# A change to a kernel

A Trainium2 kernel in raw Bass. Each change is traced through the code before it is run; then its result is given, and at the end why.

## The inputs

From the reference program:

~~~python
kernel_name = 'mk_dlrm_tower_d1_rec_r8_c673d0'
~~~

The reference program's inputs, by name, type and shape:

~~~text
dense_ctx: float32 [1024, 16]
ids: int32 [1024, 32]
tbl_0: float32 [1250, 64]
tbl_1: float32 [125000, 64]
tbl_2: float32 [1000, 64]
tbl_3: float32 [1000, 64]
tbl_4: float32 [1250, 64]
tbl_5: float32 [1000, 64]
tbl_6: float32 [1250, 64]
tbl_7: float32 [1000, 64]
tbl_8: float32 [1250, 64]
tbl_9: float32 [1250, 64]
tbl_10: float32 [1250, 64]
tbl_11: float32 [12500, 64]
tbl_12: float32 [125000, 64]
tbl_13: float32 [1250, 64]
tbl_14: float32 [1250, 64]
tbl_15: float32 [1000, 64]
tbl_16: float32 [12500, 64]
tbl_17: float32 [1250, 64]
tbl_18: float32 [1250, 64]
tbl_19: float32 [125000, 64]
tbl_20: float32 [1000, 64]
tbl_21: float32 [1250, 64]
tbl_22: float32 [1000, 64]
tbl_23: float32 [12500, 64]
tbl_24: float32 [1000, 64]
tbl_25: float32 [1000, 64]
tbl_26: float32 [1250, 64]
tbl_27: float32 [1250, 64]
tbl_28: float32 [12500, 64]
tbl_29: float32 [1000, 64]
tbl_30: float32 [1000, 64]
tbl_31: float32 [12500, 64]
W_top1: float32 [208, 512]
b_top1: float32 [512]
W_top2: float32 [512, 256]
b_top2: float32 [256]
W_top3: float32 [256, 1]
L0_rec_W0: float32 [128, 1024]
L0_rec_b0: float32 [128]
L0_rec_W1: float32 [128, 2048]
L0_rec_b1: float32 [128]
~~~

## The kernel

This version passes the check below.

~~~python
import numpy as np
import concourse.bass as bass
import concourse.mybir as mybir
from contextlib import ExitStack
def cin_tower_program(nc, ids, ident, select, w0_fwd, w0_rev, w0_far, w1, b0, b1, dense, wt1a, wt1b, bt1, wt2, bt2,
                      wt3, tables, y):
    fp32 = mybir.dt.float32
    fp32r = mybir.dt.float32r
    bf16 = mybir.dt.bfloat16
    ALU = mybir.AluOpType
    ACT = mybir.ActivationFunctionType
    AX = mybir.AxisListType
    P = 128
    Q = 32
    F = len(tables)
    D = tables[0].shape[1]
    B = y.shape[0]
    G = B // P
    ND = 4
    N = ND * P
    BPG = D // ND
    T = G * BPG
    NR = F // 4
    RT = NR + 1
    CHUNKS = [(0, 2), (2, 4), (4, 6), (6, 8), (8, 9)]
    NC = len(CHUNKS)
    Z0 = NR // 2
    Z1 = 2 * NR
    ZH = Z1 // 2
    WAY_MADE = [("split", 0), ("whole", 2), ("whole", 4), ("low", 0), ("whole", 6)]
    WAY_TAKEN = [2, 4, 6, 0]
    SPLIT = [k for kind, k in WAY_MADE if kind == "split"]
    NSH = len(SPLIT)
    NSP = 2 * NSH
    NH = ZH // 2 - NSH
    ZT = Z0 // 2 + 2 * NH
    NZ = 4
    NS = 2
    PARTS = 3
    PF = PARTS * F
    SPLITS = 4
    DS = D // SPLITS
    BPS = DS // ND
    HID = 64
    J1 = wt1a.shape[1] // P
    J2 = wt2.shape[2] // P
    GATHERED = 16 * F
    with ExitStack() as ctx:
        def sb(name, shape, dt=fp32):
            return ctx.enter_context(nc.sbuf_tensor(name, shape, dt))
        def sem(name):
            return ctx.enter_context(nc.semaphore(name))
        ids_sb = sb("ids_sb", [P, G * F], mybir.dt.int32)
        ident_sb = sb("ident_sb", [P, P], bf16)
        select_sb = sb("select_sb", [PF, RT, P], bf16)
        w0_sb = sb("w0_sb", [P, Z0, P])
        w0r_sb = sb("w0r_sb", [P, Z0, P])
        w0m_sb = sb("w0m_sb", [3 * Q, P])
        w0m_high = sb("w0m_high", [3 * Q, P], fp32r)
        w0m_stack = sb("w0m_stack", [3 * Q, P], fp32r)
        w1_sb = sb("w1_sb", [P, Z1, P])
        b0_sb = sb("b0_sb", [P, 1])
        b1_sb = sb("b1_sb", [P, 1])
        wt1a_sb = sb("wt1a_sb", [P, J1 * P])
        wt1b_sb = sb("wt1b_sb", [P, J1 * P])
        bt1_sb = sb("bt1_sb", [P, J1])
        wt2_sb = sb("wt2_sb", [P, J1, J2 * P])
        bt2_sb = sb("bt2_sb", [P, J2])
        wt3_sb = sb("wt3_sb", [P, J2])
        emb = sb("emb", [P, F, D])
        rest = sb("rest", [P, DS, F])
        parts = sb("parts", [P, 2, D, PF], bf16)
        stage = sb("stage", [P, 2, ND, PF], bf16)
        turned_x = sb("turned_x", [PF, 2, N], bf16)
        feat = sb("feat", [P, 2, RT, N])
        prod = sb("prod", [P, NZ, 2, N])
        full = sb("full", [P, NS, 2, N])
        high = sb("high", [P, NS, 2, N], fp32r)
        low = sb("low", [P, NS, 2, N], fp32r)
        far = sb("far", [Q, 2, N])
        far_stack = sb("far_stack", [3 * Q, 2, N], fp32r)
        w1_high = sb("w1_high", [P, NSP, 2, P], fp32r)
        w1_low = sb("w1_low", [P, NSP, 2, P], fp32r)
        hid = sb("hid", [P, 2, 2, N])
        rel0 = sb("rel0", [P, 2, N])
        rel1 = sb("rel1", [P, 2, N])
        acc0 = sb("acc0", [P, G * N])
        acc1 = sb("acc1", [P, G * N])
        emb_flat = emb[:, :, :].rearrange("p f d -> p (f d)")
        top_a = emb_flat[:, 0:B]
        top_b = emb_flat[:, B:2 * B]
        feat_flat = feat[:, :, :, :].rearrange("p a r n -> p (a r n)")
        h1 = feat_flat[:, 0:J1 * B].rearrange("p (j b) -> p j b", b=B)
        h2 = feat_flat[:, J1 * B:(J1 + J2) * B].rearrange("p (j b) -> p j b", b=B)
        y_sb = feat_flat[0:1, (J1 + J2) * B:(J1 + J2 + 1) * B]
        turn = [ctx.enter_context(nc.psum_tensor(f"turn{i}", [P, 2 * N], fp32)) for i in range(2)]
        turn_x = ctx.enter_context(nc.psum_tensor("turn_x", [P, N], fp32))
        out0 = ctx.enter_context(nc.psum_tensor("out0", [P, N], fp32))
        out1 = [ctx.enter_context(nc.psum_tensor(f"out1_{i}", [P, N], fp32)) for i in range(2)]
        banks = [turn[0][:, 0:N], turn[0][:, N:2 * N], turn[1][:, 0:N], turn[1][:, N:2 * N],
                 turn_x[:, :], out0[:, :], out1[0][:, :], out1[1][:, :]]
        ids_loaded = sem("ids_loaded")
        gathered = sem("gathered")
        split_step = sem("split_step")
        split = sem("split")
        ident_loaded = sem("ident_loaded")
        w0_loaded = sem("w0_loaded")
        w0_summed = sem("w0_summed")
        w0m_rounded = sem("w0m_rounded")
        w0m_split = sem("w0m_split")
        w1_loaded = sem("w1_loaded")
        bias_loaded = sem("bias_loaded")
        top_loaded = sem("top_loaded")
        acc_cleared = sem("acc_cleared")
        staged = sem("staged")
        x_turned = sem("x_turned")
        x_copied = sem("x_copied")
        selected = sem("selected")
        feat_ready = sem("feat_ready")
        prod_ready = sem("prod_ready")
        prod_used = sem("prod_used")
        full_ready = sem("full_ready")
        high_ready = sem("high_ready")
        low_ready = sem("low_ready")
        split_used = sem("split_used")
        far_ready = sem("far_ready")
        far_rounded = sem("far_rounded")
        far_split = sem("far_split")
        far_used = sem("far_used")
        w1_rounded = sem("w1_rounded")
        w1_split = sem("w1_split")
        hid_ready = sem("hid_ready")
        rel0_ready = sem("rel0_ready")
        rel1_ready = sem("rel1_ready")
        pooled0 = sem("pooled0")
        pooled1 = sem("pooled1")
        folded = sem("folded")
        top_sum = sem("top_sum")
        top_act = sem("top_act")
        stored = sem("stored")
        def wait(eng, semaphore, value):
            if not isinstance(value, int) or value > 0:
                eng.wait_ge(semaphore, value)
        def products_before(t):
            return Z0 // 2 + ZT * t
        def steps(eng, step):
            step(0, 0)
            step(1, 1)
            with eng.Fori(1, T // 2 - 2) as pair:
                step(pair * 2, 0)
                step(pair * 2 + 1, 1)
            for t in range(T - 4, T):
                step(t, t % 2)
        def is_last(t):
            return isinstance(t, int) and t == T - 1
        block = ctx.enter_context(nc.Block())
        @block.sync
        def _(sp):
            sp.dma_start(ids_sb[:, :], ids).then_inc(ids_loaded, 16)
            sp.dma_start(ident_sb[:, :], ident).then_inc(ident_loaded, 16)
            sp.dma_start(select_sb[:, :, :], select).then_inc(ident_loaded, 16)
            sp.dma_start(w0_sb[:, :, :], w0_fwd).then_inc(w0_loaded, 16)
            sp.dma_start(w0r_sb[:, :, :], w0_rev).then_inc(w0_loaded, 16)
            sp.dma_start(w0m_sb[:, :], w0_far).then_inc(w0_loaded, 16)
            sp.dma_start(b0_sb[:, :], b0).then_inc(bias_loaded, 16)
            sp.dma_start(b1_sb[:, :], b1).then_inc(bias_loaded, 16)
            sp.dma_start(w1_sb[:, :, :], w1).then_inc(w1_loaded, 16)
            sp.dma_start(wt1a_sb[:, :], wt1a).then_inc(top_loaded, 16)
            sp.dma_start(wt1b_sb[:, :], wt1b).then_inc(top_loaded, 16)
            sp.dma_start(bt1_sb[:, :], bt1).then_inc(top_loaded, 16)
            sp.dma_start(wt2_sb[:, :, :], wt2).then_inc(top_loaded, 16)
            sp.dma_start(bt2_sb[:, :], bt2).then_inc(top_loaded, 16)
            sp.dma_start(wt3_sb[:, :], wt3).then_inc(top_loaded, 16)
            sp.wait_ge(split, SPLITS * G)
            sp.dma_start(top_a[0:HID, :], dense).then_inc(top_loaded, 16)
            sp.wait_ge(top_act, 2 * J1 + 2 * J2 + 2)
            sp.dma_start(y.rearrange("b a -> a b"), y_sb).then_inc(stored, 16)
            sp.wait_ge(stored, 16)
        @block.gpsimd
        def _(pool):
            def gather(g):
                for f in range(F):
                    nc.gpsimd.indirect_dma_start(
                        emb[:, f, :], None, tables[f],
                        bass.IndirectOffsetOnAxis(ap=ids_sb[:, g * F + f:g * F + f + 1], axis=0))\
                        .then_inc(gathered, 16)
            def split_rows(g):
                pool.wait_ge(gathered, GATHERED * (g + 1))
                if g >= 2:
                    pool.wait_ge(staged, BPG * (g - 1))
                for h in range(SPLITS):
                    n = 3 * (g * SPLITS + h)
                    x = emb[:, :, h * DS:(h + 1) * DS].rearrange("p f d -> p d f")
                    p0, p1, p2 = (parts[:, g % 2, h * DS:(h + 1) * DS, F * i:F * i + F] for i in range(PARTS))
                    nc.gpsimd.tensor_copy(p0, x).then_inc(split_step, 1)
                    pool.wait_ge(split_step, n + 1)
                    if g + h > 0:
                        pool.wait_ge(split, g * SPLITS + h)
                    nc.gpsimd.tensor_tensor(rest[:, :, :], x, p0, op=ALU.subtract).then_inc(split_step, 1)
                    pool.wait_ge(split_step, n + 2)
                    nc.gpsimd.tensor_copy(p1, rest[:, :, :]).then_inc(split_step, 1)
                    pool.wait_ge(split_step, n + 3)
                    nc.gpsimd.tensor_tensor(p2, rest[:, :, :], p1, op=ALU.subtract).then_inc(split, 1)
            pool.wait_ge(ids_loaded, 16)
            for g in range(G):
                if g >= 1:
                    pool.wait_ge(split, SPLITS * g)
                gather(g)
                if g == 0:
                    nc.gpsimd.memset(acc0[:, :], 0.0).then_inc(acc_cleared, 1)
                    nc.gpsimd.memset(acc1[:, :], 0.0).then_inc(acc_cleared, 1)
                split_rows(g)
        @block.scalar
        def _(act):
            def stage_block(t, par):
                wait(act, split, t // BPS + 1)
                wait(act, x_turned, t - 1)
                src = bass.AP(parts, (t & (2 * BPG - 1)) * (ND * PF), [[2 * D * PF, P], [1, ND * PF]])
                nc.scalar.activation(stage[:, par, :, :].rearrange("p d s -> p (d s)"), src, ACT.Copy)\
                    .then_inc(staged, 1)
            def copy_x(t, par):
                wait(act, x_turned, t + 1)
                wait(act, selected, NC * (t - 1))
                nc.scalar.activation(turned_x[:, par, :], turn_x[0:PF, :], ACT.Copy).then_inc(x_copied, 1)
            def copy_chunk(t, par, c):
                lo, hi = CHUNKS[c]
                n = (NC * par + c) % 2
                wait(act, selected, NC * t + c + 1)
                nc.scalar.activation(feat[:, par, lo:hi, :],
                                     turn[n][:, 0:(hi - lo) * N].rearrange("p (r n) -> p r n", n=N),
                                     ACT.Copy).then_inc(feat_ready, 1)
            def round_pair(t, way, i):
                m = NSP * t + NSH * way + i
                at = (NSH * way + i) % NS
                wait(act, full_ready, m + 1)
                wait(act, split_used, m - NS + 1)
                nc.scalar.activation(high[:, at, :, :], full[:, at, :, :], ACT.Copy).then_inc(high_ready, 1)
            def round_far(t, par):
                wait(act, far_ready, t + 1)
                wait(act, far_used, t - 1)
                for q in (0, 2):
                    nc.scalar.activation(far_stack[Q * q:Q * q + Q, par, :], far[:, par, :], ACT.Copy)\
                        .then_inc(far_rounded, 1)
            def relu0(t, par):
                wait(act, far_used, t + 1)
                for q in (0, 2):
                    last = nc.scalar.activation(hid[Q * q:Q * q + HID, par, 0, :], out0[0:HID, :],
                                                ACT.Relu, bias=b0_sb[0:HID, :])
                last.then_inc(hid_ready, 1)
                for q in range(4):
                    h = (q + 1) % 2
                    last = nc.scalar.activation(hid[Q * q:Q * q + Q, par, 1, :], out0[Q * h:Q * h + Q, :],
                                                ACT.Relu, bias=b0_sb[Q * h:Q * h + Q, :])
                last.then_inc(hid_ready, 1)
                wait(act, pooled0, t - 1)
                nc.scalar.activation(rel0[HID:P, par, :], out0[HID:P, :], ACT.Relu,
                                     bias=b0_sb[HID:P, :]).then_inc(rel0_ready, 1)
            def relu1(t, par):
                wait(act, split_used, NSP * (t + 1))
                wait(act, pooled1, t - 1)
                nc.scalar.activation(rel1[:, par, :], out1[par][:, :], ACT.Relu,
                                     bias=b1_sb[:, :]).then_inc(rel1_ready, 1)
            stage_block(0, 0)
            stage_block(1, 1)
            copy_x(0, 0)
            copy_x(1, 1)
            for c in range(NC):
                copy_chunk(0, 0, c)
            stage_block(2, 0)
            act.wait_ge(w0_loaded, 48)
            nc.scalar.activation(w0m_high[:, :], w0m_sb[:, :], ACT.Copy).then_inc(w0m_rounded, 1)
            nc.scalar.activation(w0m_stack[0:2 * Q, :], w0m_sb[0:2 * Q, :], ACT.Copy).then_inc(w0m_rounded, 1)
            round_far(0, 0)
            act.wait_ge(w1_loaded, 16)
            for way in range(2):
                for i, k in enumerate(SPLIT):
                    k += way * ZH
                    nc.scalar.activation(w1_high[:, way * NSH + i, :, :], w1_sb[:, k:k + 2, :], ACT.Copy)\
                        .then_inc(w1_rounded, 1)
            act.wait_ge(bias_loaded, 32)
            relu0(0, 0)
            round_pair(0, 0, 0)
            def step(t, par):
                more = not is_last(t)
                if more:
                    wait(act, prod_ready, products_before(t))
                    copy_chunk(t + 1, 1 - par, 0)
                    copy_chunk(t + 1, 1 - par, 1)
                if more:
                    copy_chunk(t + 1, 1 - par, 2)
                if not (isinstance(t, int) and t == 0):
                    relu1(t - 1, 1 - par)
                if more:
                    copy_chunk(t + 1, 1 - par, 3)
                    round_far(t + 1, 1 - par)
                    copy_chunk(t + 1, 1 - par, 4)
                for i in range(NSH):
                    round_pair(t, 1, i)
                if more:
                    relu0(t + 1, 1 - par)
                if not (isinstance(t, int) and t >= T - 2):
                    copy_x(t + 2, par)
                if more:
                    round_pair(t + 1, 0, 0)
                if not (isinstance(t, int) and t >= T - 3):
                    stage_block(t + 3, 1 - par)
            steps(act, step)
            relu1(T - 1, 1)
            act.wait_ge(top_loaded, 16 * 7)
            for half in range(2):
                for j in range(J1):
                    act.wait_ge(top_sum, half * J1 + j + 1)
                    nc.scalar.activation(h1[:, j, half * N:half * N + N], banks[half * J1 + j], ACT.Relu,
                                         bias=bt1_sb[:, j:j + 1]).then_inc(top_act, 1)
            for half in range(2):
                for j in range(J2):
                    act.wait_ge(top_sum, 2 * J1 + half * J2 + j + 1)
                    nc.scalar.activation(h2[:, j, half * N:half * N + N], banks[half * J2 + j], ACT.Relu,
                                         bias=bt2_sb[:, j:j + 1]).then_inc(top_act, 1)
            for half in range(2):
                act.wait_ge(top_sum, 2 * J1 + 2 * J2 + half + 1)
                nc.scalar.activation(y_sb[:, half * N:half * N + N], banks[4 + half][0:1, :], ACT.Copy)\
                    .then_inc(top_act, 1)
        @block.vector
        def _(dve):
            def next_pair(n, at):
                wait(dve, prod_used, n - NZ + 1)
                return prod[:, at % NZ, :, :]
            def twice(tile):
                return bass.AP(tile.tensor, tile.offset, [tile.ap[0], [0, 2], [1, N]])
            def products0(t, par, n, at):
                features = feat[:, par, 0, :]
                for k in range(0, Z0, 2):
                    wait(dve, feat_ready, NC * t + (k + 2) // 2 + 1)
                    z = next_pair(n + k // 2, at + k // 2)
                    nc.vector.tensor_tensor(z, twice(features), feat[:, par, 1 + k:3 + k, :], op=ALU.mult)\
                        .then_inc(prod_ready, 1)
                wait(dve, feat_ready, NC * t + (1 + Z0) // 2 + 1)
                wait(dve, far_split, t - 1)
                nc.vector.tensor_tensor(far[:, par, :], feat[0:Q, par, 0, :], feat[0:Q, par, 1 + Z0, :],
                                        op=ALU.mult).then_inc(far_ready, 1)
            def split_far(t, par):
                wait(dve, far_rounded, 2 * (t + 1))
                wait(dve, far_used, t - 1)
                nc.vector.tensor_tensor(far_stack[Q:2 * Q, par, :], far[:, par, :],
                                        far_stack[0:Q, par, :].bitcast(fp32), op=ALU.subtract)\
                    .then_inc(far_split, 1)
            def products1(t, par, way, n, at):
                wait(dve, hid_ready, 2 * t + way + 1)
                if way == 0:
                    wait(dve, feat_ready, NC * (t + 1))
                hidden = hid[:, par, way, :]
                for kind, k in WAY_MADE:
                    partners = feat[:, par, 1 + k:3 + k, :]
                    if kind == "whole":
                        z = next_pair(n, at)
                        nc.vector.tensor_tensor(z, twice(hidden), partners, op=ALU.mult).then_inc(prod_ready, 1)
                        n, at = n + 1, at + 1
                        continue
                    i = SPLIT.index(k)
                    m = NSP * t + NSH * way + i
                    slot = (NSH * way + i) % NS
                    if kind == "split":
                        wait(dve, low_ready, m - NS + 1)
                        nc.vector.tensor_tensor(full[:, slot, :, :], twice(hidden), partners, op=ALU.mult)\
                            .then_inc(full_ready, 1)
                    else:
                        wait(dve, high_ready, m + 1)
                        wait(dve, split_used, m - NS + 1)
                        nc.vector.tensor_tensor(low[:, slot, :, :], full[:, slot, :, :],
                                                high[:, slot, :, :].bitcast(fp32), op=ALU.subtract)\
                            .then_inc(low_ready, 1)
            def pool0(t, par):
                wait(dve, rel0_ready, t + 1)
                wait(dve, pooled0, t)
                a = acc0[HID:P, bass.ds((t // BPG) * N, N)]
                nc.vector.tensor_tensor(a, a, rel0[HID:P, par, :], op=ALU.add).then_inc(pooled0, 1)
            def pool1(t, par):
                wait(dve, rel1_ready, t + 1)
                wait(dve, pooled1, t)
                a = acc1[:, bass.ds((t // BPG) * N, N)]
                nc.vector.tensor_tensor(a, a, rel1[:, par, :], op=ALU.add).then_inc(pooled1, 1)
            dve.wait_ge(w0_loaded, 48)
            nc.vector.tensor_tensor(w0_sb[:, :, :], w0_sb[:, :, :], w0r_sb[:, :, :], op=ALU.add)\
                .then_inc(w0_summed, 1)
            products0(0, 0, 0, 0)
            dve.wait_ge(w0m_rounded, 2)
            nc.vector.tensor_tensor(w0m_stack[2 * Q:3 * Q, :], w0m_sb[2 * Q:3 * Q, :],
                                    w0m_high[2 * Q:3 * Q, :].bitcast(fp32), op=ALU.subtract)\
                .then_inc(w0m_split, 1)
            split_far(0, 0)
            for way in range(2):
                for i, k in enumerate(SPLIT):
                    j = way * NSH + i
                    dve.wait_ge(w1_rounded, j + 1)
                    k += way * ZH
                    nc.vector.tensor_tensor(w1_low[:, j, :, :], w1_sb[:, k:k + 2, :],
                                            w1_high[:, j, :, :].bitcast(fp32), op=ALU.subtract)\
                        .then_inc(w1_split, 1)
            dve.wait_ge(acc_cleared, 2)
            def step(t, par):
                n = products_before(t)
                at = products_before(par)
                products1(t, par, 0, n, at)
                pool0(t, par)
                n, at = n + NH, at + NH
                if not is_last(t):
                    products0(t + 1, 1 - par, n, at)
                    n, at = n + Z0 // 2, at + Z0 // 2
                if not (isinstance(t, int) and t == 0):
                    pool1(t - 1, 1 - par)
                if not is_last(t):
                    split_far(t + 1, 1 - par)
                products1(t, par, 1, n, at)
            steps(dve, step)
            pool1(T - 1, 1)
            dve.wait_ge(top_loaded, 16 * 7)
            dve.wait_ge(pooled0, T)
            dve.wait_ge(pooled1, T)
            HG = G // 2
            for half in range(2):
                cols = slice(half * HG * N, (half + 1) * HG * N)
                for acc, top, lo in ((acc0, top_a, HID), (acc1, top_b, 0)):
                    nc.vector.tensor_reduce(
                        top[lo:P, half * N:half * N + N].rearrange("p (g b) -> p g b", b=P),
                        acc[lo:P, cols].rearrange("p (g d b) -> p g b d", d=ND, b=P),
                        axis=AX.X, op=ALU.add).then_inc(folded, 1)
        @block.tensor
        def _(pe):
            def turn_parts(t, par):
                wait(pe, staged, t + 1)
                wait(pe, x_copied, t)
                for d in range(ND):
                    last = nc.tensor.matmul(turn_x[0:PF, d * P:d * P + P], stage[:, par, d, :], ident_sb[:, :],
                                            start=True, stop=True)
                last.then_inc(x_turned, 1)
            def select_chunk(t, par, c):
                lo, hi = CHUNKS[c]
                n = (NC * par + c) % 2
                if c == 0:
                    wait(pe, x_copied, t + 1)
                wait(pe, feat_ready, NC * t + c - 1)
                for r in range(lo, hi):
                    last = nc.tensor.matmul(turn[n][:, (r - lo) * N:(r - lo) * N + N], select_sb[:, r, :],
                                            turned_x[:, par, :], start=True, stop=True)
                last.then_inc(selected, 1)
            def layer0(t, par, n, at):
                wait(pe, rel0_ready, t)
                for k in range(Z0):
                    wait(pe, prod_ready, n + k // 2 + 1)
                    last = nc.tensor.matmul(out0[:, :], w0_sb[:, k, :], prod[:, (at + k // 2) % NZ, k % 2, :],
                                            start=(k == 0), stop=False)
                    if k % 2:
                        last.then_inc(prod_used, 1)
                wait(pe, far_rounded, 2 * (t + 1))
                wait(pe, far_split, t + 1)
                nc.tensor.matmul(out0[:, :], w0m_stack[:, :], far_stack[:, par, :], start=False, stop=True)\
                    .then_inc(far_used, 1)
            def layer1(t, par, way, n, at):
                if way == 0:
                    wait(pe, rel1_ready, t - 1)
                for turn_no, k in enumerate(WAY_TAKEN):
                    for half in range(2):
                        c = 2 * turn_no + half
                        if way == 0 and c < NC and not is_last(t):
                            select_chunk(t + 1, 1 - par, c)
                        start = way == 0 and c == 0
                        stop = way == 1 and c == ZH - 1
                        if k not in SPLIT:
                            wait(pe, prod_ready, n + 1)
                            last = nc.tensor.matmul(out1[par][:, :], w1_sb[:, way * ZH + k + half, :],
                                                    prod[:, at % NZ, half, :], start=start, stop=stop)
                            if half:
                                last.then_inc(prod_used, 1)
                                n, at = n + 1, at + 1
                            continue
                        j = NSH * way + SPLIT.index(k)
                        m, slot = NSP * t + j, j % NS
                        wait(pe, high_ready, m + 1)
                        nc.tensor.matmul(out1[par][:, :], w1_high[:, j, half, :], high[:, slot, half, :],
                                         start=start, stop=False)
                        nc.tensor.matmul(out1[par][:, :], w1_low[:, j, half, :], high[:, slot, half, :],
                                         start=False, stop=False)
                        wait(pe, low_ready, m + 1)
                        last = nc.tensor.matmul(out1[par][:, :], w1_high[:, j, half, :], low[:, slot, half, :],
                                                start=False, stop=stop)
                        if half:
                            last.then_inc(split_used, 1)
            pe.wait_ge(ident_loaded, 32)
            turn_parts(0, 0)
            turn_parts(1, 1)
            for c in range(NC):
                select_chunk(0, 0, c)
            pe.wait_ge(w0_summed, 1)
            pe.wait_ge(w0m_split, 1)
            layer0(0, 0, 0, 0)
            pe.wait_ge(w1_loaded, 16)
            pe.wait_ge(w1_split, NSP)
            def step(t, par):
                n = products_before(t)
                at = products_before(par)
                layer1(t, par, 0, n, at)
                n, at = n + NH, at + NH
                if not is_last(t):
                    layer0(t + 1, 1 - par, n, at)
                    n, at = n + Z0 // 2, at + Z0 // 2
                if not (isinstance(t, int) and t >= T - 2):
                    turn_parts(t + 2, par)
                layer1(t, par, 1, n, at)
            steps(pe, step)
            pe.wait_ge(top_loaded, 16 * 7)
            pe.wait_ge(rel1_ready, T)
            for half in range(2):
                cols = slice(half * N, half * N + N)
                pe.wait_ge(folded, 2 * half + 2)
                for j in range(J1):
                    bank = banks[half * J1 + j]
                    nc.tensor.matmul(bank, wt1a_sb[:, j * P:j * P + P], top_a[:, cols], start=True, stop=False)
                    nc.tensor.matmul(bank, wt1b_sb[:, j * P:j * P + P], top_b[:, cols], start=False, stop=True)\
                        .then_inc(top_sum, 1)
            for half in range(2):
                cols = slice(half * N, half * N + N)
                pe.wait_ge(top_act, (half + 1) * J1)
                for j in range(J2):
                    for i in range(J1):
                        last = nc.tensor.matmul(banks[half * J2 + j], wt2_sb[:, i, j * P:j * P + P], h1[:, i, cols],
                                                start=(i == 0), stop=(i == J1 - 1))
                    last.then_inc(top_sum, 1)
            for half in range(2):
                cols = slice(half * N, half * N + N)
                pe.wait_ge(top_act, 2 * J1 + (half + 1) * J2)
                for i in range(J2):
                    last = nc.tensor.matmul(banks[4 + half][0:1, :], wt3_sb[:, i:i + 1], h2[:, i, cols],
                                            start=(i == 0), stop=(i == J2 - 1))
                last.then_inc(top_sum, 1)
def kernel(**inputs):
    import concourse.bacc as _bacc
    from ml_dtypes import bfloat16 as bf16
    from concourse.bass_utils import run_bass_kernel_spmd as _run
    P, F = 128, 32
    x = {k: np.asarray(v) for k, v in inputs.items()}
    B = x["ids"].shape[0]
    G = B // P
    f = np.arange(F)
    def partner(k, q):
        return (f + 4 * k + q) % F
    select = np.zeros((3, F, 9, P), bf16)
    for q in range(4):
        select[:, f, 0, F * q + f] = 1
        for k in range(8):
            select[:, partner(k, q), 1 + k, F * q + f] = 1
    select = select.reshape(3 * F, 9, P)
    w0 = x["L0_rec_W0"].reshape(P, F, F)
    fwd = np.zeros((P, 4, P), np.float32)
    rev = np.zeros((P, 4, P), np.float32)
    far = np.concatenate([w0[:, f, partner(4, 0)].T] * 3)
    w1s = x["L0_rec_W1"].reshape(P, 2, F, F)
    w1 = np.zeros((P, 16, P), np.float32)
    for q in range(4):
        rows = slice(F * q, F * q + F)
        for k in range(8):
            if k < 4:
                fwd[rows, k, :] = w0[:, f, partner(k, q)].T
            if k < 4 and k + q > 0:
                rev[rows, k, :] = w0[:, partner(k, q), f].T
            for way in range(2):
                w1[rows, way * 8 + k, :] = w1s[:, (q + way) % 2, f, partner(k, q)].T
    wt1 = x["W_top1"]
    nd = x["dense_ctx"].shape[1]
    wt1a = np.zeros((P, wt1.shape[1]), np.float32)
    wt1a[0:nd] = wt1[192:192 + nd]
    wt1a[64:128] = wt1[0:64]
    dense = np.zeros((64, B), np.float32)
    dense[0:nd] = x["dense_ctx"].T
    arrays = {
        "ids": x["ids"].reshape(G, P, F).transpose(1, 0, 2).reshape(P, G * F),
        "ident": np.eye(P, dtype=bf16), "select": select,
        "w0_fwd": fwd, "w0_rev": rev, "w0_far": far, "w1": w1,
        "b0": x["L0_rec_b0"].reshape(P, 1), "b1": x["L0_rec_b1"].reshape(P, 1),
        "dense": dense, "wt1a": wt1a, "wt1b": wt1[64:192],
        "bt1": x["b_top1"].reshape(4, P).T,
        "wt2": x["W_top2"].reshape(4, P, 256).transpose(1, 0, 2),
        "bt2": x["b_top2"].reshape(2, P).T,
        "wt3": x["W_top3"].reshape(2, P).T,
    }
    names = list(arrays)
    for i in range(F):
        arrays[f"tbl_{i}"] = x[f"tbl_{i}"]
    nc = _bacc.Bacc("TRN2", target_bir_lowering=False, num_devices=1)
    aps, feed = {}, {}
    for name, a in arrays.items():
        a = np.ascontiguousarray(a)
        feed[f"in_{name}_dram"] = a
        aps[name] = nc.dram_tensor(f"in_{name}_dram", a.shape, mybir.dt.from_np(a.dtype), kind="ExternalInput").ap()
    y = nc.dram_tensor("out_0_dram", (B, 1), mybir.dt.float32, kind="ExternalOutput").ap()
    cin_tower_program(nc, *[aps[n] for n in names], [aps[f"tbl_{i}"] for i in range(F)], y)
    r = _run(nc, [feed], core_ids=[0])
    return r.results[0]["out_0_dram"]
~~~

## The check

Each version is built for the chip and then run in the instruction-level simulator with its race detector on. The run must end, and the outputs must be finite and agree with the reference within bounds. A version can fail by a data race, a semaphore race, a deadlock, NaN or inf, wrong values, a read of memory that it has not written, or a refusal by the build. The simulator fills memory that was never written with NaN and refuses most reads of bytes that still belong to an earlier tile.

## Change 1, to the kernel above

~~~diff
--- before.py
+++ after.py
@@ -2,11 +2,10 @@
 import concourse.bass as bass
 import concourse.mybir as mybir
 from contextlib import ExitStack
-def cin_tower_program(nc, ids, ident, select, w0_fwd, w0_rev, w0_far, w1, b0, b1, dense, wt1a, wt1b, bt1, wt2, bt2,
+def cin_tower_program(nc, ids, ident, w0_fwd, w0_rev, w0_far, w1, b0, b1, dense, wt1a, wt1b, bt1, wt2, bt2,
                       wt3, tables, y):
     fp32 = mybir.dt.float32
     fp32r = mybir.dt.float32r
-    bf16 = mybir.dt.bfloat16
     ALU = mybir.AluOpType
     ACT = mybir.ActivationFunctionType
     AX = mybir.AxisListType
@@ -22,8 +21,7 @@
     T = G * BPG
     NR = F // 4
     RT = NR + 1
-    CHUNKS = [(0, 2), (2, 4), (4, 6), (6, 8), (8, 9)]
-    NC = len(CHUNKS)
+    LOADS = [(0, 3), (3, 7), (7, RT)]
     Z0 = NR // 2
     Z1 = 2 * NR
     ZH = Z1 // 2
@@ -36,14 +34,10 @@
     ZT = Z0 // 2 + 2 * NH
     NZ = 4
     NS = 2
-    PARTS = 3
-    PF = PARTS * F
-    SPLITS = 4
-    DS = D // SPLITS
-    BPS = DS // ND
     HID = 64
     J1 = wt1a.shape[1] // P
     J2 = wt2.shape[2] // P
+    FEAT_LOADED = 16 * 4
     GATHERED = 16 * F
     with ExitStack() as ctx:
         def sb(name, shape, dt=fp32):
@@ -51,8 +45,7 @@
         def sem(name):
             return ctx.enter_context(nc.semaphore(name))
         ids_sb = sb("ids_sb", [P, G * F], mybir.dt.int32)
-        ident_sb = sb("ident_sb", [P, P], bf16)
-        select_sb = sb("select_sb", [PF, RT, P], bf16)
+        ident_sb = sb("ident_sb", [P, P])
         w0_sb = sb("w0_sb", [P, Z0, P])
         w0r_sb = sb("w0r_sb", [P, Z0, P])
         w0m_sb = sb("w0m_sb", [3 * Q, P])
@@ -67,11 +60,9 @@
         wt2_sb = sb("wt2_sb", [P, J1, J2 * P])
         bt2_sb = sb("bt2_sb", [P, J2])
         wt3_sb = sb("wt3_sb", [P, J2])
-        emb = sb("emb", [P, F, D])
-        rest = sb("rest", [P, DS, F])
-        parts = sb("parts", [P, 2, D, PF], bf16)
-        stage = sb("stage", [P, 2, ND, PF], bf16)
-        turned_x = sb("turned_x", [PF, 2, N], bf16)
+        emb = sb("emb", [P, F, 2, D])
+        stage = sb("stage", [P, 2, F, ND])
+        turned_x = sb("turned_x", [P, 2, P])
         feat = sb("feat", [P, 2, RT, N])
         prod = sb("prod", [P, NZ, 2, N])
         full = sb("full", [P, NS, 2, N])
@@ -86,23 +77,21 @@
         rel1 = sb("rel1", [P, 2, N])
         acc0 = sb("acc0", [P, G * N])
         acc1 = sb("acc1", [P, G * N])
-        emb_flat = emb[:, :, :].rearrange("p f d -> p (f d)")
+        emb_flat = emb[:, :, :, :].rearrange("p f a d -> p (f a d)")
         top_a = emb_flat[:, 0:B]
         top_b = emb_flat[:, B:2 * B]
         feat_flat = feat[:, :, :, :].rearrange("p a r n -> p (a r n)")
         h1 = feat_flat[:, 0:J1 * B].rearrange("p (j b) -> p j b", b=B)
         h2 = feat_flat[:, J1 * B:(J1 + J2) * B].rearrange("p (j b) -> p j b", b=B)
         y_sb = feat_flat[0:1, (J1 + J2) * B:(J1 + J2 + 1) * B]
-        turn = [ctx.enter_context(nc.psum_tensor(f"turn{i}", [P, 2 * N], fp32)) for i in range(2)]
         turn_x = ctx.enter_context(nc.psum_tensor("turn_x", [P, N], fp32))
-        out0 = ctx.enter_context(nc.psum_tensor("out0", [P, N], fp32))
+        out0 = [ctx.enter_context(nc.psum_tensor(f"out0_{i}", [P, N], fp32)) for i in range(2)]
         out1 = [ctx.enter_context(nc.psum_tensor(f"out1_{i}", [P, N], fp32)) for i in range(2)]
-        banks = [turn[0][:, 0:N], turn[0][:, N:2 * N], turn[1][:, 0:N], turn[1][:, N:2 * N],
-                 turn_x[:, :], out0[:, :], out1[0][:, :], out1[1][:, :]]
+        spare = [ctx.enter_context(nc.psum_tensor(f"tower_{i}", [P, N], fp32)) for i in range(3)]
+        banks = [x[:, :] for x in spare + [turn_x] + out0 + out1]
+        scratch = nc.dram_tensor("features_by_row", (2 * 2 * F * N,), fp32)
         ids_loaded = sem("ids_loaded")
         gathered = sem("gathered")
-        split_step = sem("split_step")
-        split = sem("split")
         ident_loaded = sem("ident_loaded")
         w0_loaded = sem("w0_loaded")
         w0_summed = sem("w0_summed")
@@ -115,8 +104,8 @@
         staged = sem("staged")
         x_turned = sem("x_turned")
         x_copied = sem("x_copied")
-        selected = sem("selected")
-        feat_ready = sem("feat_ready")
+        x_stored = sem("x_stored")
+        feat_loaded = [sem(f"feat_loaded_{i}") for i in range(len(LOADS))]
         prod_ready = sem("prod_ready")
         prod_used = sem("prod_used")
         full_ready = sem("full_ready")
@@ -158,7 +147,6 @@
         def _(sp):
             sp.dma_start(ids_sb[:, :], ids).then_inc(ids_loaded, 16)
             sp.dma_start(ident_sb[:, :], ident).then_inc(ident_loaded, 16)
-            sp.dma_start(select_sb[:, :, :], select).then_inc(ident_loaded, 16)
             sp.dma_start(w0_sb[:, :, :], w0_fwd).then_inc(w0_loaded, 16)
             sp.dma_start(w0r_sb[:, :, :], w0_rev).then_inc(w0_loaded, 16)
             sp.dma_start(w0m_sb[:, :], w0_far).then_inc(w0_loaded, 16)
@@ -171,64 +159,73 @@
             sp.dma_start(wt2_sb[:, :, :], wt2).then_inc(top_loaded, 16)
             sp.dma_start(bt2_sb[:, :], bt2).then_inc(top_loaded, 16)
             sp.dma_start(wt3_sb[:, :], wt3).then_inc(top_loaded, 16)
-            sp.wait_ge(split, SPLITS * G)
+            def store_x(t, par):
+                wait(sp, x_copied, t + 1)
+                for copy in range(2):
+                    dst = bass.AP(scratch, (2 * par + copy) * F * N, [[P, P], [1, P]])
+                    sp.dma_start(dst, turned_x[:, par, :]).then_inc(x_stored, 16)
+            def load_features(t, par, part):
+                lo, hi = LOADS[part]
+                for q in range(4):
+                    rows = slice(Q * q, Q * q + Q)
+                    if lo == 0:
+                        sp.dma_start(feat[rows, par, 0, :], bass.AP(scratch, 2 * par * F * N, [[N, Q], [1, N]]))\
+                            .then_inc(feat_loaded[part], 16)
+                    first = max(lo, 1)
+                    src = bass.AP(scratch, (2 * par * F + 4 * (first - 1) + q) * N,
+                                  [[N, Q], [4 * N, hi - first], [1, N]])
+                    sp.dma_start(feat[rows, par, first:hi, :], src).then_inc(feat_loaded[part], 16)
+            store_x(0, 0)
+            store_x(1, 1)
+            sp.wait_ge(x_stored, 64)
+            for part in range(len(LOADS)):
+                load_features(0, 0, part)
+            def step(t, par):
+                if not is_last(t):
+                    store_count, made_count = 32 * (t + 2), NSP * t
+                    if not isinstance(t, int):
+                        store_count, made_count = sp.snap(store_count), sp.snap(made_count)
+                    wait(sp, x_stored, store_count)
+                    wait(sp, full_ready, made_count)
+                    load_features(t + 1, 1 - par, 0)
+                    wait(sp, prod_ready, products_before(t) - 1)
+                    load_features(t + 1, 1 - par, 1)
+                    wait(sp, prod_ready, products_before(t))
+                    load_features(t + 1, 1 - par, 2)
+                if not (isinstance(t, int) and t >= T - 2):
+                    store_x(t + 2, par)
+            steps(sp, step)
+            sp.wait_ge(staged, T)
             sp.dma_start(top_a[0:HID, :], dense).then_inc(top_loaded, 16)
             sp.wait_ge(top_act, 2 * J1 + 2 * J2 + 2)
             sp.dma_start(y.rearrange("b a -> a b"), y_sb).then_inc(stored, 16)
             sp.wait_ge(stored, 16)
         @block.gpsimd
         def _(pool):
-            def gather(g):
+            pool.wait_ge(ids_loaded, 16)
+            for g in range(G):
+                if g >= 2:
+                    pool.wait_ge(staged, BPG * (g - 1))
                 for f in range(F):
                     nc.gpsimd.indirect_dma_start(
-                        emb[:, f, :], None, tables[f],
+                        emb[:, f, g % 2, :], None, tables[f],
                         bass.IndirectOffsetOnAxis(ap=ids_sb[:, g * F + f:g * F + f + 1], axis=0))\
                         .then_inc(gathered, 16)
-            def split_rows(g):
-                pool.wait_ge(gathered, GATHERED * (g + 1))
-                if g >= 2:
-                    pool.wait_ge(staged, BPG * (g - 1))
-                for h in range(SPLITS):
-                    n = 3 * (g * SPLITS + h)
-                    x = emb[:, :, h * DS:(h + 1) * DS].rearrange("p f d -> p d f")
-                    p0, p1, p2 = (parts[:, g % 2, h * DS:(h + 1) * DS, F * i:F * i + F] for i in range(PARTS))
-                    nc.gpsimd.tensor_copy(p0, x).then_inc(split_step, 1)
-                    pool.wait_ge(split_step, n + 1)
-                    if g + h > 0:
-                        pool.wait_ge(split, g * SPLITS + h)
-                    nc.gpsimd.tensor_tensor(rest[:, :, :], x, p0, op=ALU.subtract).then_inc(split_step, 1)
-                    pool.wait_ge(split_step, n + 2)
-                    nc.gpsimd.tensor_copy(p1, rest[:, :, :]).then_inc(split_step, 1)
-                    pool.wait_ge(split_step, n + 3)
-                    nc.gpsimd.tensor_tensor(p2, rest[:, :, :], p1, op=ALU.subtract).then_inc(split, 1)
-            pool.wait_ge(ids_loaded, 16)
-            for g in range(G):
-                if g >= 1:
-                    pool.wait_ge(split, SPLITS * g)
-                gather(g)
                 if g == 0:
                     nc.gpsimd.memset(acc0[:, :], 0.0).then_inc(acc_cleared, 1)
                     nc.gpsimd.memset(acc1[:, :], 0.0).then_inc(acc_cleared, 1)
-                split_rows(g)
+                pool.wait_ge(gathered, GATHERED * (g + 1))
         @block.scalar
         def _(act):
             def stage_block(t, par):
-                wait(act, split, t // BPS + 1)
+                wait(act, gathered, GATHERED * (t // BPG + 1))
                 wait(act, x_turned, t - 1)
-                src = bass.AP(parts, (t & (2 * BPG - 1)) * (ND * PF), [[2 * D * PF, P], [1, ND * PF]])
-                nc.scalar.activation(stage[:, par, :, :].rearrange("p d s -> p (d s)"), src, ACT.Copy)\
-                    .then_inc(staged, 1)
+                src = bass.AP(emb, (t & (2 * BPG - 1)) * ND, [[F * 2 * D, P], [2 * D, F], [1, ND]])
+                nc.scalar.activation(stage[:, par, :, :], src, ACT.Copy).then_inc(staged, 1)
             def copy_x(t, par):
                 wait(act, x_turned, t + 1)
-                wait(act, selected, NC * (t - 1))
-                nc.scalar.activation(turned_x[:, par, :], turn_x[0:PF, :], ACT.Copy).then_inc(x_copied, 1)
-            def copy_chunk(t, par, c):
-                lo, hi = CHUNKS[c]
-                n = (NC * par + c) % 2
-                wait(act, selected, NC * t + c + 1)
-                nc.scalar.activation(feat[:, par, lo:hi, :],
-                                     turn[n][:, 0:(hi - lo) * N].rearrange("p (r n) -> p r n", n=N),
-                                     ACT.Copy).then_inc(feat_ready, 1)
+                wait(act, x_stored, 32 * (t - 1))
+                nc.scalar.activation(turned_x[:, par, :], turn_x[:, 0:P], ACT.Copy).then_inc(x_copied, 1)
             def round_pair(t, way, i):
                 m = NSP * t + NSH * way + i
                 at = (NSH * way + i) % NS
@@ -242,18 +239,19 @@
                     nc.scalar.activation(far_stack[Q * q:Q * q + Q, par, :], far[:, par, :], ACT.Copy)\
                         .then_inc(far_rounded, 1)
             def relu0(t, par):
+                wait(act, prod_ready, products_before(t - 1))
                 wait(act, far_used, t + 1)
                 for q in (0, 2):
-                    last = nc.scalar.activation(hid[Q * q:Q * q + HID, par, 0, :], out0[0:HID, :],
+                    last = nc.scalar.activation(hid[Q * q:Q * q + HID, par, 0, :], out0[par][0:HID, :],
                                                 ACT.Relu, bias=b0_sb[0:HID, :])
                 last.then_inc(hid_ready, 1)
                 for q in range(4):
                     h = (q + 1) % 2
-                    last = nc.scalar.activation(hid[Q * q:Q * q + Q, par, 1, :], out0[Q * h:Q * h + Q, :],
+                    last = nc.scalar.activation(hid[Q * q:Q * q + Q, par, 1, :], out0[par][Q * h:Q * h + Q, :],
                                                 ACT.Relu, bias=b0_sb[Q * h:Q * h + Q, :])
                 last.then_inc(hid_ready, 1)
                 wait(act, pooled0, t - 1)
-                nc.scalar.activation(rel0[HID:P, par, :], out0[HID:P, :], ACT.Relu,
+                nc.scalar.activation(rel0[HID:P, par, :], out0[par][HID:P, :], ACT.Relu,
                                      bias=b0_sb[HID:P, :]).then_inc(rel0_ready, 1)
             def relu1(t, par):
                 wait(act, split_used, NSP * (t + 1))
@@ -264,8 +262,6 @@
             stage_block(1, 1)
             copy_x(0, 0)
             copy_x(1, 1)
-            for c in range(NC):
-                copy_chunk(0, 0, c)
             stage_block(2, 0)
             act.wait_ge(w0_loaded, 48)
             nc.scalar.activation(w0m_high[:, :], w0m_sb[:, :], ACT.Copy).then_inc(w0m_rounded, 1)
@@ -282,18 +278,10 @@
             round_pair(0, 0, 0)
             def step(t, par):
                 more = not is_last(t)
-                if more:
-                    wait(act, prod_ready, products_before(t))
-                    copy_chunk(t + 1, 1 - par, 0)
-                    copy_chunk(t + 1, 1 - par, 1)
-                if more:
-                    copy_chunk(t + 1, 1 - par, 2)
                 if not (isinstance(t, int) and t == 0):
                     relu1(t - 1, 1 - par)
                 if more:
-                    copy_chunk(t + 1, 1 - par, 3)
                     round_far(t + 1, 1 - par)
-                    copy_chunk(t + 1, 1 - par, 4)
                 for i in range(NSH):
                     round_pair(t, 1, i)
                 if more:
@@ -330,12 +318,13 @@
                 return bass.AP(tile.tensor, tile.offset, [tile.ap[0], [0, 2], [1, N]])
             def products0(t, par, n, at):
                 features = feat[:, par, 0, :]
+                wait(dve, feat_loaded[0], 2 * FEAT_LOADED * (t + 1))
                 for k in range(0, Z0, 2):
-                    wait(dve, feat_ready, NC * t + (k + 2) // 2 + 1)
+                    if k == 2:
+                        wait(dve, feat_loaded[1], FEAT_LOADED * (t + 1))
                     z = next_pair(n + k // 2, at + k // 2)
                     nc.vector.tensor_tensor(z, twice(features), feat[:, par, 1 + k:3 + k, :], op=ALU.mult)\
                         .then_inc(prod_ready, 1)
-                wait(dve, feat_ready, NC * t + (1 + Z0) // 2 + 1)
                 wait(dve, far_split, t - 1)
                 nc.vector.tensor_tensor(far[:, par, :], feat[0:Q, par, 0, :], feat[0:Q, par, 1 + Z0, :],
                                         op=ALU.mult).then_inc(far_ready, 1)
@@ -348,7 +337,7 @@
             def products1(t, par, way, n, at):
                 wait(dve, hid_ready, 2 * t + way + 1)
                 if way == 0:
-                    wait(dve, feat_ready, NC * (t + 1))
+                    wait(dve, feat_loaded[2], FEAT_LOADED * (t + 1))
                 hidden = hid[:, par, way, :]
                 for kind, k in WAY_MADE:
                     partners = feat[:, par, 1 + k:3 + k, :]
@@ -427,34 +416,22 @@
                         axis=AX.X, op=ALU.add).then_inc(folded, 1)
         @block.tensor
         def _(pe):
-            def turn_parts(t, par):
+            def turn_features(t, par):
                 wait(pe, staged, t + 1)
                 wait(pe, x_copied, t)
-                for d in range(ND):
-                    last = nc.tensor.matmul(turn_x[0:PF, d * P:d * P + P], stage[:, par, d, :], ident_sb[:, :],
-                                            start=True, stop=True)
-                last.then_inc(x_turned, 1)
-            def select_chunk(t, par, c):
-                lo, hi = CHUNKS[c]
-                n = (NC * par + c) % 2
-                if c == 0:
-                    wait(pe, x_copied, t + 1)
-                wait(pe, feat_ready, NC * t + c - 1)
-                for r in range(lo, hi):
-                    last = nc.tensor.matmul(turn[n][:, (r - lo) * N:(r - lo) * N + N], select_sb[:, r, :],
-                                            turned_x[:, par, :], start=True, stop=True)
-                last.then_inc(selected, 1)
+                nc.tensor.matmul(turn_x[:, 0:P], stage[:, par, :, :].rearrange("p f d -> p (f d)"), ident_sb[:, :],
+                                 start=True, stop=True, is_transpose=True).then_inc(x_turned, 1)
             def layer0(t, par, n, at):
-                wait(pe, rel0_ready, t)
+                wait(pe, rel0_ready, t - 1)
                 for k in range(Z0):
                     wait(pe, prod_ready, n + k // 2 + 1)
-                    last = nc.tensor.matmul(out0[:, :], w0_sb[:, k, :], prod[:, (at + k // 2) % NZ, k % 2, :],
+                    last = nc.tensor.matmul(out0[par][:, :], w0_sb[:, k, :], prod[:, (at + k // 2) % NZ, k % 2, :],
                                             start=(k == 0), stop=False)
                     if k % 2:
                         last.then_inc(prod_used, 1)
                 wait(pe, far_rounded, 2 * (t + 1))
                 wait(pe, far_split, t + 1)
-                nc.tensor.matmul(out0[:, :], w0m_stack[:, :], far_stack[:, par, :], start=False, stop=True)\
+                nc.tensor.matmul(out0[par][:, :], w0m_stack[:, :], far_stack[:, par, :], start=False, stop=True)\
                     .then_inc(far_used, 1)
             def layer1(t, par, way, n, at):
                 if way == 0:
@@ -462,8 +439,6 @@
                 for turn_no, k in enumerate(WAY_TAKEN):
                     for half in range(2):
                         c = 2 * turn_no + half
-                        if way == 0 and c < NC and not is_last(t):
-                            select_chunk(t + 1, 1 - par, c)
                         start = way == 0 and c == 0
                         stop = way == 1 and c == ZH - 1
                         if k not in SPLIT:
@@ -486,11 +461,9 @@
                                                 start=False, stop=stop)
                         if half:
                             last.then_inc(split_used, 1)
-            pe.wait_ge(ident_loaded, 32)
-            turn_parts(0, 0)
-            turn_parts(1, 1)
-            for c in range(NC):
-                select_chunk(0, 0, c)
+            pe.wait_ge(ident_loaded, 16)
+            turn_features(0, 0)
+            turn_features(1, 1)
             pe.wait_ge(w0_summed, 1)
             pe.wait_ge(w0m_split, 1)
             layer0(0, 0, 0, 0)
@@ -505,7 +478,7 @@
                     layer0(t + 1, 1 - par, n, at)
                     n, at = n + Z0 // 2, at + Z0 // 2
                 if not (isinstance(t, int) and t >= T - 2):
-                    turn_parts(t + 2, par)
+                    turn_features(t + 2, par)
                 layer1(t, par, 1, n, at)
             steps(pe, step)
             pe.wait_ge(top_loaded, 16 * 7)
@@ -535,7 +508,6 @@
                 last.then_inc(top_sum, 1)
 def kernel(**inputs):
     import concourse.bacc as _bacc
-    from ml_dtypes import bfloat16 as bf16
     from concourse.bass_utils import run_bass_kernel_spmd as _run
     P, F = 128, 32
     x = {k: np.asarray(v) for k, v in inputs.items()}
@@ -544,12 +516,6 @@
     f = np.arange(F)
     def partner(k, q):
         return (f + 4 * k + q) % F
-    select = np.zeros((3, F, 9, P), bf16)
-    for q in range(4):
-        select[:, f, 0, F * q + f] = 1
-        for k in range(8):
-            select[:, partner(k, q), 1 + k, F * q + f] = 1
-    select = select.reshape(3 * F, 9, P)
     w0 = x["L0_rec_W0"].reshape(P, F, F)
     fwd = np.zeros((P, 4, P), np.float32)
     rev = np.zeros((P, 4, P), np.float32)
@@ -574,7 +540,7 @@
     dense[0:nd] = x["dense_ctx"].T
     arrays = {
         "ids": x["ids"].reshape(G, P, F).transpose(1, 0, 2).reshape(P, G * F),
-        "ident": np.eye(P, dtype=bf16), "select": select,
+        "ident": np.eye(P, dtype=np.float32),
         "w0_fwd": fwd, "w0_rev": rev, "w0_far": far, "w1": w1,
         "b0": x["L0_rec_b0"].reshape(P, 1), "b1": x["L0_rec_b1"].reshape(P, 1),
         "dense": dense, "wt1a": wt1a, "wt1b": wt1[64:192],
~~~

### Trace

1. The diff in order.
- Header, constants: `select`, bf16, CHUNKS, NC, PARTS, SPLITS go; LOADS and `FEAT_LOADED = 64` arrive.
- SBUF: `emb` becomes [P, F, 2, D], `stage` [P, 2, F, ND], `turned_x` [P, 2, P], all fp32; `rest`, `parts` and `select_sb` go.
- PSUM: two `turn` tensors go; `out0` is doubled and three spares appear. DRAM: `scratch`.
- Semaphores: `split`, `split_step`, `selected`, `feat_ready` go; `x_stored` and three `feat_loaded` arrive.
- SP: `store_x`, `load_features` and a per-step loop.
- Pool: no splitting, gathers into two slots. ACT: staging from `emb`, no chunk copies, a new wait in `relu0`.
- DVE: waits on `feat_loaded`. PE: one transpose, `out0[par]`, no selects. Host: fp32 identity.

2. Sizes. The passing views need 2B columns in F*D. With B=1024 and D=64 (the sizes that fit those views), G=8, BPG=16, T=128. PSUM is 3+1+2+2 = 8 banks. `emb` grows to 16 KiB per partition, while `parts` (24 KiB), `rest` (2 KiB) and `select_sb` leave. Space shrinks.

3. Are the layouts right? The transpose puts row f*4+d of `stage` on that partition, 128 batch columns, fp32 in and out. `store_x` writes `[[P, P], [1, P]]`, so feature f, column d*128+b lands at f*512+d*128+b. The two copies cover rows 0..63. The load begins at `4 * (first - 1) + q` with f added; its maximum is 28+3+31=62. Each row is written before `sp.wait_ge(x_stored, 64)` passes. `select` produced the same (f+4k+q)%32.

4. Staging: `(t & 31) * 4` runs 0..124, that is slot*64 plus the depth offset, matching `emb[:, f, g % 2, :]`. Gather g=2 waits for staged>=16, the last reader of slot 0. For g=1 no staged wait is needed, and `pool.wait_ge(gathered, GATHERED * (g + 1))` keeps group 1's increments from mixing with ACT's wait for 512. That closes the gather semaphore.

5. `out0`: `layer0(t+1)` waits for rel0_ready >= t, so `relu0(t-1)` has read the same bank. `relu0(t+1)` overwrites `hid[:, 1-par]`, last read by products1(t-1, 1). Its wait is products_before(t) = 2+8t, the count after DVE step t-1. The reuse is covered; at t=0 the value is 2.

6. `x_stored`: at SP step t the value is 32(t+2), and stores 0..t+1 have been issued, exactly 32(t+2). `copy_x(t+2)` waits for 32(t+1), a partial total, but it stands after `relu0(t+1)`, which depends on features t+1, loaded after SP saw 32(t+2). No mixed count is possible there.

7. Feature overwrites. Load t+1 rows 0..2 wait for full_ready >= 2t. The way-1 `full` of t-1 is number 2t and reads rows 1,2; row 0's last reader was earlier. Rows 3..6 wait for 2+8t-1, so only k=6 (rows 7,8) of t-1 may be left. Rows 7,8 wait for 2+8t. For t=0, buffer 1 is fresh. The write-after-read side holds.

8. Counts. Part 0 makes 4*(1+1)=8 DMAs, 128 = `2 * FEAT_LOADED`; parts 1 and 2 make 4 each, 64. Rows: k=0 needs 1,2 (part 0); k=2 needs 3,4, and far needs row 5 (part 1); products1 needs 7,8 (part 2). The totals match.

9. Can another load's increments meet these waits? First trip: SP issues load(0) parts 0,1,2, then enters step(0,0). `store_count` is 64, already met; `made_count` is 0, so `wait` emits nothing. `load_features(1, 1, 0)` is issued at once. Now sixteen DMAs are in flight on `feat_loaded[0]`, 256 in total, while DVE waits for 128 in products0(0,...). DVE's wait is not ordered before the second 128 in any way.

10. Part 1 at t=0: SP waits for prod_ready >= 1, which the k=0 product gives. DVE then waits for `feat_loaded[1]` >= 64, while load(1,1,1) adds another 64. This is the same shape.

11. Part 2, middle trip t=50: load(51) part 2 waits for prod_ready >= 402, the end of DVE step 49. DVE's wait for load(50) part 2, `FEAT_LOADED * (t + 1)` = 3264, stands in products1(50, 0), after that point. SP never waits on `feat_loaded` either. So on the first trip, where the same order stands at t=0, loads 0 and 1 of part 2 can be in flight together, totalling 128; at t=50 SP's `x_stored` wait for 1664 counts `store_x(51)`, issued behind load 50 on the same engines. For part 0 in the middle, full_ready >= 100 puts DVE beyond its wait for load 50; only the first trip is open. Part 1 is likewise closed in the middle.

12. Does queue order close step 11? All these loads issue from SP. The Trainium skill's page "DMA: Bandwidth & Descriptors" says that completion is not FIFO per issuing engine, and that two DMAs in flight sharing one semaphore can let the wait for the first pass early. Each DMA here has 32 partitions outermost, spread over 16 engines. A fast engine may finish its part of load 1 before a slow engine finishes load 0. The value 64 does not then prove rows 7,8 of load 0. The printed code has no wait between them that covers load 0's part 2.

13. The same waits bear on `scratch`: `store_x(t+2)` overwrites the copy that load(t) part 2 reads. One cover runs x_copied, copy_x, full_ready 2t+2, and DVE's `feat_loaded[2]` wait, which is ambiguous on the first trip.

14. Deadlock check. SP step t needs x_copied t+2, from ACT step t-1; PE's turn t+2 needs staged t+3, from ACT step t-1, and x_copied t+2. None points forward. At the end only load(127) is made, `is_last` skips the rest, and `staged >= T` precedes the dense write over `emb`.

15. Weighing. Layout, counts, banks and buffer reuse hold. The open fault is the shared semaphore, on the first trip of parts 0, 1 and 2. The forecast is a semaphore race, met first at the `feat_loaded[0]` wait for 128. The doubt is whether the detector treats one SP queue's DMAs as finishing in order; if so, the version should pass.

Verdict before the run: it fails with a semaphore race (chance of passing: 42 in 100).

### Result

The version failed with a semaphore race.

~~~text
SemaphoreRace: SP (I-90) increments semaphore 115:feat_loaded_0 from 128 to 144 and is not ordered after DVE (I-1417)'s wait for it >= 128, which can be met by SP (I-73) (incremented it to 16), SP (I-74) (incremented it to 32), SP (I-75) (incremented it to 48), SP (I-76) (incremented it to 64), SP (I-77) (incremented it to 80), SP (I-78) (incremented it to 96), SP (I-79) (incremented it to 112), SP (I-80) (incremented it to 128) and also by SP (I-74) (incremented it to 32), SP (I-75) (incremented it to 48), SP (I-76) (incremented it to 64), SP (I-77) (incremented it to 80), SP (I-78) (incremented it to 96), SP (I-79) (incremented it to 112), SP (I-80) (incremented it to 128) and this update: on hardware the wait may pass after either.
~~~

## Trying a fix

Step 9 found it: `feat_loaded_0` going 128 to 144 is the second load's first increment beside DVE's wait for 128. Steps 10, 11 and 13 share the cure: SP must see each load complete before issuing its successor. The unordered pair `store_x(0, 0)`, `store_x(1, 1)` gets the same wait.

~~~diff
--- before.py
+++ after.py
@@ -177,4 +177,5 @@
                     sp.dma_start(feat[rows, par, first:hi, :], src).then_inc(feat_loaded[part], 16)
             store_x(0, 0)
+            sp.wait_ge(x_stored, 32)
             store_x(1, 1)
             sp.wait_ge(x_stored, 64)
@@ -188,8 +189,11 @@
                     wait(sp, x_stored, store_count)
                     wait(sp, full_ready, made_count)
+                    wait(sp, feat_loaded[0], 2 * FEAT_LOADED * (t + 1))
                     load_features(t + 1, 1 - par, 0)
                     wait(sp, prod_ready, products_before(t) - 1)
+                    wait(sp, feat_loaded[1], FEAT_LOADED * (t + 1))
                     load_features(t + 1, 1 - par, 1)
                     wait(sp, prod_ready, products_before(t))
+                    wait(sp, feat_loaded[2], FEAT_LOADED * (t + 1))
                     load_features(t + 1, 1 - par, 2)
                 if not (isinstance(t, int) and t >= T - 2):
~~~

Every increment of load t+1 now follows all the increments that DVE's wait for load t counts, and `store_x(t + 2)` follows the last read of its half of `scratch`. The new waits name loads already issued, so they add no cycle. The counts match eight, four and four DMAs of 16. The remaining risk is a hidden fault in the transpose, the `emb` slots or the added register-valued waits on SP; the trace's steps 3 to 5 hold, which favours a pass. Chance of passing: 83 in 100.

The patched version passed the check.

The run confirms that the patched order passes the check; the patched version was not run on a chip. The waits on `feat_loaded` cure the fault. On part 2 they give up the overlap of loads 0 and 1. On parts 0 and 1 they do so only on the first trip, since later SP's waits for `full_ready` and `prod_ready` already put DVE past its wait for load t. SP stands still until the part it is about to load again has landed for t. `sp.wait_ge(x_stored, 32)` was not tested alone: `copy_x(2, 0)` already follows SP's wait for 64, so its need is not proven.

## Why change 1 failed

An increment that a `>=` wait did not count is safe when it is ordered after that wait, or after all the increments that the wait counted. The message states this rule by its failing case: the wait may pass on the counted updates or on the later one.

A chip can be harmed (not run): a wait that passes early lets DVE read stale rows of `feat`. The first kernel filled `feat` by ACT copies counted in `feat_ready`, with no DMA.

The trace in hindsight. The forecast was right, and by the true cause. Steps 9 and 12 decided it, and the result settles the doubt of step 15 about one queue's order. Recounted, step 11's counts hold: 2+8*50 is 402, 64*51 is 3264, 64*2 is 128. The part 1 and part 2 races of steps 10 and 11 are not in the message; the patched version closes both with SP's own waits, which also put the reads of `scratch` in step 13 before the next `store_x` on that half. Step 14 is incomplete: x_copied t+2 serves the loads of SP step t, while its `store_x(t + 2, par)` waits for t+3, from ACT step t; no cycle follows.

To carry over. When DMA loads are prefetched into alternating buffers on one cumulative semaphore, check on the first trip as well as a middle one that, before the next load on that semaphore is issued, the consumer has passed its wait for the load before it, or that load's full count has been reached, shown by a wait of the issuer or of an engine that the issuer follows.
